# A change to a kernel

A Trainium2 kernel in raw Bass. Each change is traced through the code before it is run; then its result is given, and at the end why.

## The inputs

The reference program's inputs, by name, type and shape:

~~~text
L0_attn_a_x: float32 [8, 256, 128]
L0_attn_a_Wq: float32 [128, 128]
L0_attn_a_Wk: float32 [128, 128]
L0_attn_a_Wv: float32 [128, 128]
L0_attn_a_Wo: float32 [128, 128]
L0_attn_b_w_qkv: float32 [128, 3072]
L0_attn_b_w_out: float32 [1024, 128]
L0_ffn_gate_w: float32 [8, 128]
L0_ffn_gate_b: float32 [8]
L0_ffn_w1: float32 [8, 256, 128]
L0_ffn_b1: float32 [8, 256]
L0_ffn_w3: float32 [8, 256, 128]
L0_ffn_b3: float32 [8, 256]
L0_ffn_w2: float32 [8, 128, 128]
L0_ffn_b2: float32 [8, 128]
L0_ffn_sw1: float32 [256, 128]
L0_ffn_sb1: float32 [256]
L0_ffn_sw3: float32 [256, 128]
L0_ffn_sb3: float32 [256]
L0_ffn_sw2: float32 [128, 128]
L0_ffn_sb2: float32 [128]
L1_attn_a_W_Q: float32 [128, 128]
L1_attn_a_W_K: float32 [128, 128]
L1_attn_a_W_V: float32 [128, 128]
L1_attn_a_W_O: float32 [128, 128]
L1_attn_b_W_up: float32 [128, 256]
L1_attn_b_b_up: float32 [256]
L1_attn_b_conv_w: float32 [128, 3]
L1_attn_b_conv_b: float32 [128]
L1_attn_b_W_delta: float32 [128, 128]
L1_attn_b_b_delta: float32 [128]
L1_attn_b_W_B: float32 [128, 64]
L1_attn_b_b_B: float32 [64]
L1_attn_b_W_C: float32 [128, 64]
L1_attn_b_b_C: float32 [64]
L1_attn_b_A_log: float32 [128, 64]
L1_attn_b_D_skip: float32 [128]
L1_attn_b_W_down: float32 [128, 128]
L1_attn_b_b_down: float32 [128]
L1_ffn_gate_w: float32 [32, 128]
L1_ffn_w_gate_up: float32 [32, 128, 128]
L1_ffn_w_down: float32 [32, 64, 128]
L1_ffn_shared_w_gate_up: float32 [128, 128]
L1_ffn_shared_w_down: float32 [64, 128]
~~~

## The kernel

This version passes the check below. Parts that the changes do not touch are left out, as marked.

~~~python
from contextlib import ExitStack
import concourse.bass as bass
from concourse import mybir
LAYERS = 8
PASSES = 4
ALU = mybir.AluOpType
ACT = mybir.ActivationFunctionType
AX_X = mybir.AxisListType.X
F32 = mybir.dt.float32
BF16 = mybir.dt.bfloat16
F32R = mybir.dt.float32r
P = 128
T = 512
NT = T // P
L = 256
NB = T // L
H = 16
DA = 8
DB = 64
E0, K0 = 8, 2
E1, K1 = 32, 4
CAP = 128
ALPHA, LIMIT = 1.702, 7.0
WARM = {"first": 4, "features": 10, "parts": 24, "residual": 3}
BIG = 1e30
def layout(parts):
    at, where = 0, {}
    for name, width in parts:
        where[name] = (at, width)
        at += width
    return where, at
def tables():
    const = layout([("mean", P), ("centre", P), ("ident", P), ("eps", 1), ("cosq", L), ("sinq", L),
                    ("cosk", L), ("sink", L), ("keep", T), ("heads", P), ("hot", 2 * P), ("rows", 4),
                    ("seg0", NT * E0), ("seg1", NT * E1)])
    half = layout([("pick", 16 * P), ("lower", P), ("ones", P), ("hide", P),
                   ("identb", P)])
    groups = [
        layout([("wq", P), ("wk", P)] + [(f"{w}{e}", P) for w in ("wv", "wo") for e in range(DA)]),
        layout([("gate", E0), ("gate_b", E0), ("b1g", 9), ("b1l", 9), ("b3g", 9), ("b3l", 9), ("b2", P)]
# ... lines 41 to 47 stand in the diff
                ("skip", P), ("b_down", 1), ("a_log", 64)]),
    ]
    return const, half, groups
def up_tables():
    return [layout([(f"{w}{e}", P) for e in range(E0 + 1) for w in ("w1g", "w3g", "w1l", "w3l")]),
            layout([(f"{w}{p}", P) for p in range(E1 // 2) for w in ("g", "u")])]
class Core:
    def __init__(self, nc, ctx, const_in, half_in, weights_in, up_in):
        self.nc, self.ctx = nc, ctx
        self.const_in, self.half_in, self.weights_in, self.up_in = const_in, half_in, weights_in, up_in
        self.const_at, self.half_at, self.group_at = tables()
        sb = self.sb
        self.const = sb("const", [P, self.const_at[1]])
        self.half = sb("half", [P, self.half_at[1]], BF16)
        self.weights = {g: sb(f"weights{g}", [P, self.group_at[g][1]]) for g in (3, 4, 5)}
        self.up_at = up_tables()
        self.up_high, self.up_low, self.up_whole = {}, {}, {}
        self.x = sb("x_resid", [P, PASSES, T])
        self.xn = sb("x_norm", [P, 2, T])
        self.sq = sb("x_square", [P, T])
        self.xc = sb("x_centred", [P, T])
        self.a_neg = sb("a_neg", [P, 64])
        self.base = sb("base", [P, 2, E1])
        self.banks = ctx.enter_context(nc.psum_tensor("banks", [P, 8, 512], F32))
        self.bank = [self.banks[:, i, :] for i in range(8)]
        self.tokens = [ctx.enter_context(nc.semaphore(f"tokens{p}")) for p in range(PASSES)]
# ... lines 74 to 82 left out
    def sb(self, name, shape, dt=F32):
        return self.ctx.enter_context(self.nc.sbuf_tensor(name, shape, dt, side="left"))
    def hold_weights(self, ctx, groups):
        for g in groups:
            self.weights[g] = ctx.enter_context(
                self.nc.sbuf_tensor(f"weights{g}", [P, self.group_at[g][1]], F32, side="left"))
# ... lines 89 to 92 left out
    def hold_whole(self, ctx, n, side):
        self.up_whole[n] = ctx.enter_context(
            self.nc.sbuf_tensor(f"up_whole{n}", [P, self.up_at[n][1]], F32, side=side))
    def room(self, number):
        home, side = ExitStack(), ("right", "left")[number % 2]
        def sb(name, shape, dt=F32):
            return home.enter_context(self.nc.sbuf_tensor(f"{name}_{number}", shape, dt, side=side))
# ... lines 100 to 118 left out
    def w(self, g, name):
        at, width = self.group_at[g][0][name]
        return self.weights[g][:, at:at + width]
    def up_parts(self, n, name):
        at, width = self.up_at[n][0][name]
        return self.up_high[n][:, at:at + width], self.up_low[n][:, at:at + width]
    def semaphores(self, layer, names):
        self.generations.pop(0).close()
        self.generations.append(self.ctx.enter_context(ExitStack()))
        self.opened += 1
        return {n: self.generations[-1].enter_context(self.nc.semaphore(f"{layer}{self.opened}_{n}")) for n in names}
# ... lines 130 to 142 left out
class Chain:
    def __init__(self, sem):
        self.sem, self.count = sem, 0
    def on(self, engine):
        def link(ins):
            self.count += 1
            ins.then_inc(self.sem, 1)
            engine.wait_ge(self.sem, self.count)
        return link
class Following:
    def __init__(self, piece, engine, nxt, host):
        self.piece, self.engine, self.done = piece, engine, 0
        self.count = nxt.pieces if nxt else 0
        self.upto = nxt.within[host] if nxt else []
    def slot(self, n):
        while self.done < self.count and self.done < self.upto[n]:
            self.piece(self.engine, 0, self.done)
            self.done += 1
    def rest(self):
        while self.done < self.count:
            self.piece(self.engine, 0, self.done)
            self.done += 1
# ... lines 165 to 171 left out
def keep_clock(k, pe, n, bank=5):
    for _ in range(n):
        pe.matmul(k.bank[bank][:], k.h("identb"), k.half[:, 0:512], start=True, stop=True)
def turn_in(k, x_in, nxt):
# ... lines 176 to 178 left out
    with ExitStack() as ctx:
        tok = ctx.enter_context(nc.sbuf_tensor("tok_in", [P, PASSES, NT, P], F32, side="left"))
        block = ctx.enter_context(nc.Block(no_gpsimd_drain=True))
        @block.sync
        def _(sp):
            k.zero_stale(sp, s)
            first = k.const_at[0]["cosq"][0]
            sp.dma_start(tok[:, 0], x_in[0].rearrange("(j p) d -> p j d", p=P)).then_inc(k.tokens[0], 16)
            sp.dma_start(k.const[:, 0:first], k.const_in[:, 0:first]).then_inc(k.loaded_first, 16)
            for p in range(1, PASSES):
                sp.dma_start(tok[:, p], x_in[p].rearrange("(j p) d -> p j d", p=P)).then_inc(k.tokens[p], 16)
            k.load_tables(sp)
        @block.tensor
        def _(pe):
            pe.wait_ge(k.loaded_first, 16)
            def turn(p):
# ... lines 195 to 197 left out
                for j in range(NT):
                    ins = pe.transpose(k.bank[BANKS[p]][:, j * P:(j + 1) * P], tok[:, p, j, :], k.c("ident"))
# ... lines 200 to 226 left out
def cut_product(pe, out, weights, tokens):
    (w_high, w_low), (x_high, x_low) = weights, tokens
    pe.matmul(out, w_high, x_high, start=True, stop=False)
    pe.matmul(out, w_high, x_low, start=False, stop=False)
    return pe.matmul(out, w_low, x_high, start=False, stop=True)
PREP = ["n_cent", "n_sq", "n_copy", "n_var", "n_ln", "n_rstd", "n_out", "x_high", "x_low"]
# ... lines 233 to 239 left out
def prepare_scalar(k, act, s, p, n):
    if n == 0:
# ... lines 242 to 245 left out
        act.activation(k.xc[:], k.bank[7][:], ACT.Copy).then_inc(s["n_copy"], 1)
# ... lines 247 to 252 left out
def prepare_gpsimd(k, pool, s, p):
    pool.wait_ge(s["n_rstd"], p + 1)
    pool.tensor_tensor(k.xn[:, p % 2, :], k.xc[:], k.sq[:], ALU.mult).then_inc(s["n_out"], 1)
def cut_scalar(k, act, s, p, x_high):
    act.wait_ge(s["n_out"], p + 1)
    act.activation(x_high[:, p % 2, :], k.xn[:, p % 2, :], ACT.Copy).then_inc(s["x_high"], 1)
def cut_vector(k, dve, s, p, x_high, x_low):
    dve.wait_ge(s["x_high"], p + 1)
    dve.tensor_tensor(x_low[:, p % 2, :], k.xn[:, p % 2, :], x_high[:, p % 2, :].bitcast(F32), ALU.subtract) \
        .then_inc(s["x_low"], 1)
ROUTE = ["logits", "r_diff", "r_exp", "r_mask", "r_count", "r_cw", "r_turned", "r_rows", "r_kept"]
def route_logits(k, pe, s, p, g, experts):
    pe.wait_ge(s["n_out"], p + 1)
    for j in range(NT):
        ins = pe.matmul(k.bank[7][:, j * experts:(j + 1) * experts], k.xn[:, p % 2, j * P:(j + 1) * P],
                        k.w(g, "gate"), start=True, stop=True)
# ... lines 269 to 278 left out
def route_turn(k, pe, s, p, cw):
    pe.wait_ge(s["r_cw"], p + 1)
    rows = cw.shape[2]
    for j in range(NT):
        ins = pe.transpose(k.bank[7][0:rows, j * P:(j + 1) * P], cw[:, j, :], k.c("ident"))
    ins.then_inc(s["r_turned"], 1)
def route_halve(k, act, s, p, rows):
# ... lines 286 to 288 left out
    act.activation(rows[:], k.bank[7][0:rows.shape[0], :], ACT.Copy, scale=0.5).then_inc(s["r_rows"], 1)
def route_keep(sp, s, p, rows, kept):
    sp.wait_ge(s["r_rows"], p + 1)
    sp.dma_start(kept[p % 2], rows[:]).then_inc(s["r_kept"], 16)
# ... lines 293 to 296 left out
def route_vector(k, dve, s, link, buf, p, n, experts, choices, bias, seg, cap):
# ... lines 298 to 309 left out
    if n == 1:
# ... lines 311 to 313 left out
        link(dve.tensor_tensor(buf["score"][:], buf["exp"][:], spread(buf["sum"][:], full, 2), ALU.mult))
# ... lines 315 to 320 left out
    if n == 2:
        link(dve.tensor_reduce(buf["top"][:], buf["over"][:], AX_X, ALU.add))
        link(dve.tensor_scalar(buf["top"][:], buf["top"][:], -1.0, float(choices), ALU.mult, ALU.add))
        link(dve.tensor_tensor(buf["equal"][:], ranked[:], last, ALU.is_equal))
        link(dve.tensor_tensor_scan(flat(buf["rank"]), k.c(seg), flat(buf["equal"]), 0.0, ALU.mult, ALU.add))
        link(dve.tensor_tensor(buf["rank"][:], buf["rank"][:], spread(buf["top"][:], full, 2), ALU.is_le))
        link(dve.tensor_tensor(buf["equal"][:], buf["equal"][:], buf["rank"][:], ALU.mult))
        link(dve.tensor_tensor(buf["over"][:], buf["over"][:], buf["equal"][:], ALU.add))
    if n == 3:
# ... lines 330 to 333 left out
        ins = dve.tensor_tensor(cw, buf["score"][:], buf["over"][:], ALU.mult)
        if not cap:
            ins.then_inc(s["r_cw"], 1)
        else:
# ... lines 338 to 340 left out
            link(dve.tensor_tensor(cw, cw, spread(buf["sum"][:], full, 2), ALU.mult))
    if n == 4 and cap:
# ... lines 343 to 346 left out
        dve.tensor_tensor(cw, cw, buf["rank"][:], ALU.mult).then_inc(s["r_cw"], 1)
def route_buffers(k, sb, number, experts, width, base):
# ... lines 349 to 353 left out
    buf["rows"] = sb("r_rows", [experts, T])
# ... lines 355 to 358 left out
def linear_attention(k, number):
    nc = k.nc
    G, N = 0, DA
# ... lines 362 to 364 left out
    s = k.semaphores("lin", ["q", "k", "links", "q_low", "k_low", "feat", "ksum", "prod", "den", "floor", "inv", "qn",
                             "v", "kv", "state", "weighted", "y", "done", "keep", "up_high", "up_low"] + PREP)
    w = lambda name: k.w(G, name)
    links = Chain(s["links"])
    home, sb = k.room(number)
# ... lines 370 to 372 left out
    def tensor(pe, p, n):
# ... lines 374 to 381 left out
        if n == 2:
# ... lines 383 to 387 left out
            pe.matmul(k.bank[3][:], w("wq"), k.xn[:, p % 2, :], start=True, stop=True).then_inc(s["q"], 1)
            pe.matmul(k.bank[4][:], w("wk"), k.xn[:, p % 2, :], start=True, stop=True).then_inc(s["k"], 1)
# ... lines 390 to 420 left out
    def gpsimd(pool, p, n):
        if n == 1:
            prepare_gpsimd(k, pool, s, p)
        if n == 4:
            pool.wait_ge(s["ksum"], p + 1)
            pool.tensor_tensor(prod[:], ksum[:], q[:], ALU.mult).then_inc(s["prod"], 1)
        if n == 6:
            pool.wait_ge(s["inv"], p + 1)
            pool.tensor_tensor(qn[:, p % 2, :], q[:], inv[:], ALU.mult).then_inc(s["qn"], 1)
    def vector(dve, p, n):
# ... lines 431 to 442 left out
        if n == 4:
            dve.wait_ge(s["feat"], 2 * p + 2)
            dve.tensor_tensor_scan(ksum[:], k.bank[2][:], kk[:, p % 2, :], 0.0, ALU.mult, ALU.add) \
# ... lines 446 to 451 left out
    def run(nxt):
        kv, state = sb("lin_kv", [P, 2, T]), sb("lin_state", [P, 2, T])
        weighted = sb("lin_weighted", [P, 2, T])
        with nc.Block(no_gpsimd_drain=True) as block:
            programs(nxt, block, kv, state, weighted)
    def programs(nxt, block, kv, state, weighted):
# ... lines 458 to 463 left out
        def _(pe):
# ... lines 465 to 472 left out
            def value(g):
# ... lines 474 to 477 left out
                pe.matmul(k.bank[g % 2][:], w(f"wv{e}"), k.xn[:, p % 2, :], start=True, stop=True).then_inc(s["v"], 1)
            def project(g):
                p, e = g // N, g % N
                pe.wait_ge(s["weighted"], g + 1)
                if e == 0 and p >= 1:
                    pe.wait_ge(s["done"], p)
# ... lines 484 to 497 left out
        def _(act):
# ... lines 499 to 501 left out
            for p in range(1, PASSES):
                for n in range(3):
                    scalar(act, p, n)
                for cols in cuts[3 * p - 3:3 * p]:
                    act.activation(k.up_high[0][:, cols], k.up_whole[0][:, cols], ACT.Copy).then_inc(s["up_high"], 1)
# ... lines 507 to 509 left out
        def _(pool):
            follow = Following(nxt.gpsimd, pool, nxt, "lin")
            gpsimd(pool, 0, 6)
            for g in range(ALL):
# ... lines 514 to 519 left out
                pool.tensor_tensor(weighted[:, g % 2, :], state[:, g % 2, :], qn[:, p % 2, :], ALU.mult) \
# ... lines 521 to 532 left out
        def _(dve):
            follow = Following(nxt.vector, dve, nxt, "lin")
            def residual(p):
                dve.wait_ge(s["y"], N * (p + 1))
                dve.tensor_tensor(k.x[:, p, :], k.x[:, p, :], k.bank[6][:], ALU.add).then_inc(s["done"], 1)
            for g in range(ALL):
                p, e = g // N, g % N
                dve.wait_ge(s["v"], g + 1)
                dve.tensor_tensor(kv[:, g % 2, :], k.bank[g % 2][:], kk[:, p % 2, :], ALU.mult).then_inc(s["kv"], 1)
# ... lines 542 to 544 left out
                dve.tensor_tensor_scan(state[:, g % 2, :], k.bank[2][:], kv[:, g % 2, :], 0.0, ALU.mult, ALU.add) \
# ... lines 546 to 557 left out
def biased_ffn(k, number):
    nc = k.nc
    G, N, W = 1, E0 + 1, E0 + 1
    WIDE = 2
    PAIRS = ((0, 1), (2, 3), (4, 6))
    ALL = PASSES * N
    s = k.semaphores("ffn0", ["dve", "h", "cw0", "cw1", "h1", "h3", "gate", "linear", "tanh", "act", "down",
                              "cw_rows", "summed", "done"] + PREP + ROUTE)
    w = lambda name: k.w(G, name)
    links = Chain(s["dve"])
    home, sb = k.room(number)
# ... lines 569 to 571 left out
    x_high, x_low = sb("ffn0_x_high", [P, 2, T], F32R), sb("ffn0_x_low", [P, 2, T], F32R)
# ... lines 573 to 575 left out
    def spread_rows(sp, wide, p):
        for e in range(E0):
            c = p * E0 + e
            if c >= WIDE:
                ahead = c - WIDE
                sp.wait_ge(s["act"], ahead // E0 * N + ahead % E0 + 2)
            sp.dma_start(wide[:, c % WIDE, :], buf["kept"][p % 2, e].partition_broadcast(P)) \
                .then_inc(s[f"cw{c % WIDE}"], 16)
    def sync(sp, p):
        route_keep(sp, s, p, buf["rows"], buf["kept"])
# ... lines 586 to 600 left out
    def scalar(act, p, n):
# ... lines 602 to 605 left out
        if n == 3:
            cut_scalar(k, act, s, p, x_high)
        if n == 5:
            route_exp(act, s, p, buf)
        if n == 8:
            route_halve(k, act, s, p, buf["rows"])
            act.activation(cwr[0:W, p % 2, :], k.bank[7][0:W, :], ACT.Copy).then_inc(s["cw_rows"], 1)
# ... lines 613 to 615 left out
    def vector(dve, p, n):
# ... lines 617 to 621 left out
        if n == 3:
            cut_vector(k, dve, s, p, x_high, x_low)
# ... lines 624 to 627 left out
    def run(nxt):
        s1 = [sb(f"ffn0_s1{c}", [P, 2, T]) for c in "gl"]
        hg, hl = sb("ffn0_hg", [P, 2, T]), sb("ffn0_hl", [P, 2, T])
        th = sb("ffn0_th", [P, 2, T])
        p1 = sb("ffn0_p1", [P, T])
        a = sb("ffn0_a", [P, 2, T])
        wide = sb("ffn0_wide", [P, WIDE, T])
        with nc.Block(no_gpsimd_drain=True) as block:
            programs(nxt, block, s1, hg, hl, th, p1, a, wide)
    def programs(nxt, block, s1, hg, hl, th, p1, a, wide):
        @block.sync
        def _(sp):
            k.zero_stale(sp, s)
            for p in range(PASSES):
                if p:
                    sync(sp, p)
                spread_rows(sp, wide, p)
        @block.tensor
        def _(pe):
# ... lines 647 to 654 left out
            def up(g):
                p, e = g // N, g % N
                if e == 0:
                    pe.wait_ge(s["x_low"], p + 1)
                for n, (name, freed) in enumerate((("w1g", "h1"), ("w3g", "h3"), ("w1l", "h1"), ("w3l", "h3"))):
# ... lines 660 to 662 left out
                    cut_product(pe, k.bank[PAIRS[pair % 3][n % 2]][:], k.up_parts(0, f"{name}{expert(e)}"), (x_high[:, p % 2, :], x_low[:, p % 2, :])) \
                        .then_inc(s["h"], 1)
            def down(g):
                p, e = g // N, g % N
                pe.wait_ge(s["act"], g + 1)
                if e == 0 and p >= 1:
                    pe.wait_ge(s["done"], p)
                pe.matmul(k.bank[5][:], w(f"w2{expert(e)}"), a[:, g % 2, :], start=(e == 0), stop=False) \
                    .then_inc(s["down"], 1)
# ... lines 672 to 678 left out
            for g in range(ALL):
# ... lines 680 to 682 left out
                if g >= 1:
                    down(g - 1)
            down(ALL - 1)
# ... lines 686 to 688 left out
        def _(act):
# ... lines 690 to 701 left out
            for g in range(ALL):
# ... lines 703 to 705 left out
                act.wait_ge(s["gate"], g + 1)
                if g >= 2:
                    act.wait_ge(s["act"], g - 1)
                act.activation(th[:, g % 2, :], hg[:, g % 2, :], ACT.Tanh, scale=ALPHA / 2).then_inc(s["tanh"], 1)
# ... lines 710 to 717 left out
        def _(pool):
            follow = Following(nxt.gpsimd, pool, nxt, "ffn0")
            for g in range(ALL):
                pool.wait_ge(s["h3"], 2 * g + 1)
                pool.tensor_scalar(hg[:, g % 2, :], hg[:, g % 2, :], LIMIT, -BIG, ALU.min, ALU.max) \
                    .then_inc(s["gate"], 1)
# ... lines 724 to 732 left out
        def _(dve):
            link = links.on(dve)
            follow = Following(nxt.vector, dve, nxt, "ffn0")
            def hidden(g):
                e = g % N
                for c, h in enumerate((hg, hl)):
                    dve.wait_ge(s["h1"], 2 * g + c + 1)
                    dve.wait_ge(s["h"], 4 * g + 2 * c + 2)
                    dve.scalar_tensor_tensor(h[:, g % 2, :], k.bank[PAIRS[(2 * g + c) % 3][1]][:], w("b3" + "gl"[c])[:, expert(e):expert(e) + 1],
                                             s1[c][:, g % 2, :], ALU.add, ALU.mult).then_inc(s["h3"], 1)
            def residual(p):
                dve.wait_ge(s["summed"], p + 1)
                dve.tensor_tensor(k.x[:, p, :], k.x[:, p, :], k.bank[5][:], ALU.add).then_inc(s["done"], 1)
            hidden(0)
            hidden(1)
            for g in range(ALL):
                dve.wait_ge(s["tanh"], g + 1)
                link(dve.scalar_tensor_tensor(p1[:], th[:, g % 2, :], 1.0, hg[:, g % 2, :], ALU.add, ALU.mult))
                dve.wait_ge(s["linear"], g + 1)
                link(dve.scalar_tensor_tensor(p1[:], hl[:, g % 2, :], 1.0, p1[:], ALU.add, ALU.mult))
                if g + 2 < ALL:
                    hidden(g + 2)
                if g >= 2:
                    dve.wait_ge(s["down"], g - 1)
                if g % N == 0:
                    dve.tensor_scalar(a[:, g % 2, :], p1[:], 0.5, None, ALU.mult).then_inc(s["act"], 1)
                else:
                    c = g // N * E0 + g % N - 1
                    dve.wait_ge(s[f"cw{c % WIDE}"], 16 * (c // WIDE + 1))
                    dve.tensor_tensor(a[:, g % 2, :], p1[:], wide[:, c % WIDE, :], ALU.mult).then_inc(s["act"], 1)
# ... lines 763 to 771 left out
    return Stage(s, home, N, {"lin": (1, 2, 3, 4, 5, 6, 7, 9), "wide": (0,) * 7 + (1, 3, 3, 4, 5, 6, 7, 7, 8)},
                 tensor, scalar, gpsimd, vector, run, prepared, sync)
def rotary_attention(k, number):
# ... lines 775 to 781 left out
    s = k.semaphores("rot", ["proj", "roped", "q", "k", "km", "vm", "cleared", "scores", "max", "probs", "turned", "pt", "pv",
                             "links", "inv", "wide", "wide_t", "raw", "ot", "y", "done", "up_high", "up_low"] + PREP)
# ... lines 784 to 788 left out
    home, sb = k.room(number)
# ... lines 790 to 793 left out
    def tensor(pe, p, n):
        if n == 6:
# ... lines 796 to 800 left out
            if p >= 2:
                pe.wait_ge(s["done"], p - 1)
# ... lines 803 to 805 left out
        if 9 <= n - late(p) < 13:
# ... lines 807 to 810 left out
            pe.matmul(k.bank[7][:], w(("wq", "wqf", "wk", "wkf")[c]), k.xn[:, p % 2, :], start=True, stop=True) \
                .then_inc(s["proj"], 1)
        if n == 13 + late(p):
            pe.wait_ge(s["roped"], 4 * p + 4)
            for j in range(NT):
                ins = pe.matmul(k.bank[7][:, j * P:(j + 1) * P], k.xn[:, p % 2, j * P:(j + 1) * P], w("wv"),
                                start=True, stop=True)
            ins.then_inc(s["proj"], 1)
    def scalar(act, p, n):
# ... lines 820 to 823 left out
        if n == 13 + late(p):
            act.wait_ge(s["proj"], 5 * p + 5)
            act.wait_ge(s["cleared"], 1)
            for c in range(4):
                heads = vm[:, p % 2].rearrange("p t (j c) x -> p t j c x", c=4)
                ins = act.activation(heads[:, :, :, c, c * DA:(c + 1) * DA],
                                     k.bank[7][:].rearrange("p (t j c e) -> p t j c e", t=NT, j=4, c=4)[:, :, :, c, :],
                                     ACT.Copy)
            ins.then_inc(s["vm"], 1)
    def gpsimd(pool, p, n):
# ... lines 834 to 843 left out
        for c in {14: (0, 1), 15: (2, 3)}.get(n, ()):
            if c == 0:
                pool.wait_ge(s["k"], p + 1)
            pool.tensor_scalar(km[:, p % 2, c, :], kk[:], k.c("rows")[:, c:c + 1], 1.0, ALU.mult, ALU.mult) \
                .then_inc(s["km"], 1)
    def vector(dve, p, n):
        if 9 <= n - late(p) < 13:
# ... lines 851 to 856 left out
            dve.tensor_tensor(two((t1, t2)[c % 2][:]), two(k.bank[7]), table(("cosq", "sinq", "cosk", "sink")[c]),
                              ALU.mult).then_inc(s["roped"], 1)
    def run(nxt):
# ... lines 860 to 863 left out
        wide = sb("rot_wide", [P, NT, H, DA])
        raw, ot = sb("rot_raw", [P, T]), sb("rot_ot", [P, T])
        k.hold_whole(home, 1, "right")
        with nc.Block(no_gpsimd_drain=True) as block:
            programs(nxt, block, pin, pt, low, den, inv, wide, raw, ot)
    def programs(nxt, block, pin, pt, low, den, inv, wide, raw, ot):
# ... lines 870 to 876 left out
        def _(pe):
            follow = Following(nxt.tensor, pe, nxt, "rot")
            def ahead(p, n):
# ... lines 880 to 882 left out
                if n == 6:
                    pe.wait_ge(s["vm"], PASSES)
                    pe.wait_ge(s["done"], PASSES - 1)
# ... lines 886 to 928 left out
            def turn_shares(p):
                pe.wait_ge(s["wide"], p + 1)
# ... lines 931 to 934 left out
                for j in range(NT):
                    ins = pe.transpose(k.bank[7][:, j * P:(j + 1) * P],
                                       wide[:, j].rearrange("p h e -> p (h e)"), k.c("ident"))
# ... lines 938 to 980 left out
        def _(pool):
            follow = Following(nxt.gpsimd, pool, nxt, "rot")
            pool.wait_ge(k.up_loaded[1], 16)
            def widen(p):
                pool.wait_ge(s["inv"], p + 1)
                pool.tensor_copy(wide[:], spread(inv[:], [P, NT, H, DA], 3)).then_inc(s["wide"], 1)
# ... lines 987 to 1001 left out
        def _(dve):
# ... lines 1003 to 1008 left out
            def invert(p):
                dve.wait_ge(s["probs"], NS * (p + 1))
                if p >= 1:
                    dve.wait_ge(s["wide"], p)
# ... lines 1013 to 1016 left out
            def normalise(p):
# ... lines 1018 to 1021 left out
                dve.tensor_tensor(ot[:], raw[:], k.bank[7][:], ALU.mult).then_inc(s["ot"], 1)
            def residual(p):
                dve.wait_ge(s["y"], p + 1)
                dve.tensor_tensor(k.x[:, p, :], k.x[:, p, :], k.bank[7][:], ALU.add).then_inc(s["done"], 1)
# ... lines 1026 to 1056 left out
def wide_attention(k, number):
# ... lines 1058 to 1062 left out
    s = k.semaphores("wide", ["proj", "moved", "v", "v_in", "scores", "max", "probs", "rden", "scaled", "turned",
                              "pt", "pv", "ot", "y", "done"] + PREP)
# ... lines 1065 to 1067 left out
    home, sb = k.room(number)
# ... lines 1069 to 1077 left out
    def project(pe, n):
# ... lines 1079 to 1086 left out
        pe.matmul(k.bank[7][:], wcol(n % 2 * HP + pair % HP), k.xn[:, p % 2, :], start=True, stop=True) \
            .then_inc(s["proj"], 1)
        issued["proj"] = n + 1
    def values(pe, c):
# ... lines 1091 to 1096 left out
        pe.matmul(k.bank[7][:], k.xn[:, p % 2, j * P:(j + 1) * P], k.weights[G][:, first:first + 512],
                  start=True, stop=True).then_inc(s["v"], 1)
        issued["v"] = c + 1
    def move(act, n):
# ... lines 1101 to 1104 left out
        act.activation(part[:, r, :], k.bank[7][:], ACT.Copy,
# ... lines 1106 to 1134 left out
    def run(nxt):
# ... lines 1136 to 1139 left out
        with nc.Block(no_gpsimd_drain=True) as block:
            programs(nxt, block, pin, pt, low, den, rden, ot)
    def programs(nxt, block, pin, pt, low, den, rden, ot):
# ... lines 1143 to 1148 left out
        def _(pe):
            follow = Following(nxt.tensor, pe, nxt, "wide")
            def free_bank():
                if follow.done >= 1:
                    pe.wait_ge(nxt.s["n_copy"], 1)
                if follow.done >= 2:
                    pe.wait_ge(nxt.s["n_ln"], 1)
                if follow.done >= 5:
                    pe.wait_ge(nxt.s["r_diff"], 1)
            def scores(i):
# ... lines 1159 to 1163 left out
                for t in range(2):
                    for m in range(2):
                        rows = slice(64 * m, 64 * m + 64)
                        ins = pe.matmul(k.bank[2 * (i % 2) + m][:, t * L:(t + 1) * L],
                                        q[rows, r, b * L + t * P:b * L + (t + 1) * P],
                                        kk[rows, r, b * L:(b + 1) * L], start=True, stop=True)
# ... lines 1170 to 1180 left out
            def weigh(i):
# ... lines 1182 to 1186 left out
                if i % NS == 0 and p >= 1:
                    pe.wait_ge(s["done"], p)
# ... lines 1189 to 1233 left out
        def _(act):
            follow = Following(nxt.scalar, act, nxt, "wide")
            move(act, 2)
            for i in range(ALL + 2):
# ... lines 1238 to 1257 left out
                if i >= 2 and i % 2 == 1:
# ... lines 1259 to 1262 left out
                    act.activation(ot[:, pair % HP, :], k.bank[6][:], ACT.Copy).then_inc(s["ot"], 1)
            follow.rest()
        @block.gpsimd
        def _(pool):
            follow = Following(nxt.gpsimd, pool, nxt, "wide")
            for i in range(ALL):
                pool.wait_ge(s["rden"], i + 1)
                for m in range(2):
                    for t in range(2):
                        n, part = 2 * m + t, pin[:, i % RING, m, t * L:(t + 1) * L]
                        ins = pool.tensor_scalar(part, part, rden[:, i % RING, n:n + 1], 1.0, ALU.mult, ALU.mult)
# ... lines 1274 to 1280 left out
        def _(dve):
            follow = Following(nxt.vector, dve, nxt, "wide")
            def residual(p):
                dve.wait_ge(s["y"], p + 1)
                dve.tensor_tensor(k.x[:, p, :], k.x[:, p, :], k.bank[6][:], ALU.add).then_inc(s["done"], 1)
# ... lines 1286 to 1295 left out
                    dve.tensor_copy(pt[:, i % 2, 1, :], k.bank[5][:]).then_inc(s["pt"], 1)
                if 1 <= i <= ALL:
                    invert(i - 1)
                if i < ALL:
                    dve.wait_ge(s["scores"], i + 1)
                    dve.tensor_reduce(low[:, i % RING, :],
                                      k.banks[:, 2 * (i % 2):2 * (i % 2) + 2, :].rearrange("p m (t c) -> p (m t) c", c=L),
                                      AX_X, ALU.max, negate=True).then_inc(s["max"], 1)
                if 11 <= at_slot < 15 and p + 1 < PASSES:
                    store_values(dve, 8 * (p + 1) + at_slot - 11)
                if 3 <= at_slot < 7 and p < PASSES:
                    store_values(dve, 8 * p + 4 + at_slot - 3)
                if p == PASSES - 1:
                    follow.slot(at_slot)
                if i >= NS + 2 and (i - 2) % NS == 0 and i < ALL + 2:
                    residual(p - 1)
            residual(PASSES - 1)
            follow.rest()
    return Stage(s, home, 9, {"ffn0": (1, 2, 3, 4, 5, 6, 7, 8, 9)}, tensor, scalar, gpsimd, vector, run)
def capped_ffn(k, number):
    nc = k.nc
    G, N = 4, E1 // 2 + 1
    WIDE = 4
# ... lines 1319 to 1325 stand in the diff
    links = Chain(s["dve"])
    home, sb = k.room(number)
    buf = route_buffers(k, sb, number, E1, E1, k.base[:, number // 7, :])
    x_high, x_low = sb("ffn1_x_high", [P, 2, T], F32R), sb("ffn1_x_low", [P, 2, T], F32R)
    def spread_rows(sp, wide, p):
        for n in range(1, N):
            c = p * (N - 1) + n - 1
            if c >= WIDE:
                before = c - WIDE
                sp.wait_ge(s["act"], before // (N - 1) * N + before % (N - 1) + 2)
            for half in range(2):
                sp.dma_start(wide[64 * half:64 * half + 64, c % WIDE, :],
                             buf["kept"][p % 2, 2 * n - 2 + half].partition_broadcast(64)).then_inc(s[f"cw{c % WIDE}"], 16)
    def sync(sp, p):
        route_keep(sp, s, p, buf["rows"], buf["kept"])
    def tensor(pe, p, n):
        if n == 0:
            if p == 0:
                pe.wait_ge(k.w_loaded[G], 16)
            if p >= 1:
                pe.wait_ge(s["r_rows"], p)
            prepare_tensor(k, pe, s, p, 0)
        if n == 2:
            prepare_tensor(k, pe, s, p, 1)
        if n == 5:
            route_logits(k, pe, s, p, G, E1)
        if n == 10:
            route_counts(k, pe, s, p, E1, buf["mask"])
        if n == 13:
            route_turn(k, pe, s, p, buf["cw"])
    def scalar(act, p, n):
        if n == 0:
            prepare_scalar(k, act, s, p, 0)
        if n == 2:
            prepare_scalar(k, act, s, p, 1)
        if n == 4:
            cut_scalar(k, act, s, p, x_high)
        if n == 6:
            route_exp(act, s, p, buf)
        if n == 14:
            route_halve(k, act, s, p, buf["rows"])
    def gpsimd(pool, p, n):
        if n == 3:
            prepare_gpsimd(k, pool, s, p)
    def vector(dve, p, n):
        link = links.on(dve)
        if n == 4:
            cut_vector(k, dve, s, p, x_high, x_low)
        for part, at in enumerate((5, 6, 7, 8, 11)):
            if n == at:
                route_vector(k, dve, s, link, buf, p, part, E1, K1, None, "seg1", True)
    def prepared(pe):
        pe.wait_ge(s["r_rows"], 1)
# ... lines 1379 to 1388 stand in the diff
            whole = lambda p: x_out[p].rearrange("(j p) d -> p j d", p=P)
            for p in range(PASSES):
                if p:
                    sync(sp, p)
                spread_rows(sp, wide, p)
                if nxt is None and p >= 2:
                    sp.wait_ge(s["copied"], p - 1)
                    sp.dma_start(whole(p - 2), tok[:, p - 2]).then_inc(s["stored"], 16)
            if nxt and nxt.sync:
                nxt.sync(sp, 0)
            if nxt is None:
                sp.wait_ge(s["copied"], PASSES - 1)
                sp.dma_start(whole(PASSES - 2), tok[:, PASSES - 2]).then_inc(s["stored"], 16)
                for half in range(2):
                    sp.wait_ge(s["copied"], PASSES + half)
                    sp.dma_start(whole(PASSES - 1)[:, 2 * half:2 * half + 2], tok[:, PASSES - 1, 2 * half:2 * half + 2]) \
                        .then_inc(s["stored"], 16)
                sp.wait_ge(s["stored"], 16 * (PASSES + 1))
        @block.tensor
        def _(pe):
            follow = Following(nxt and nxt.tensor, pe, nxt, "ffn1")
            def turn(p):
                pe.wait_ge(s["done"], p + 1)
                pe.wait_ge(s["r_rows"], min(p + 3, PASSES))
                if p >= 1:
                    pe.wait_ge(s["copied"], p)
                for j in range(NT):
                    bank = 4 if p + 1 == PASSES and j >= 2 else 7
                    ins = pe.transpose(k.bank[bank][:, j * P:(j + 1) * P], k.x[:, p, j * P:(j + 1) * P], k.c("ident"))
                    if p + 1 == PASSES and j == 1:
                        ins.then_inc(s["turned"], 1)
                ins.then_inc(s["turned"], 1)
            def ahead(p, n):
                if nxt is None and n == 0 and p >= 3:
                    pe.wait_ge(s["copied"], p - 2)
                if nxt is None and n == 15 and p >= 2:
                    turn(p - 2)
                if p < PASSES:
                    tensor(pe, p, n)
                    return
                if n == 0:
                    pe.wait_ge(s["r_rows"], PASSES)
                follow.slot(n)
            def up(g):
                p, n = g // N, g % N
                if n == 0:
# ... lines 1435 to 1450 stand in the diff
                if n == 0 and p >= 1:
                    pe.wait_ge(s["done"], p)
                rows = rows_of(n)
                pe.matmul(k.bank[5][:], w("sd" if n == 0 else f"d{n - 1}")[0:rows, :], a[0:rows, g % (LAG + 1), :],
                          start=(n == 0), stop=(n == N - 1)).then_inc(s["down"], 1)
            up(0)
            up(1)
            up(2)
            up(3)
            for g in range(ALL):
                if 1 <= g < ALL - 3:
                    up(g + 3)
                ahead(g // N + 1, g % N)
                if g >= LAG:
                    down(g - LAG)
            for g in range(ALL - LAG, ALL):
                down(g)
            follow.rest()
            keep_clock(k, pe, WARM["residual"], bank=3)
            if nxt is None:
                turn(PASSES - 1)
        @block.scalar
        def _(act):
            follow = Following(nxt and nxt.scalar, act, nxt, "ffn1")
            k.table(act, "exp_and_others")
            def take(p):
                act.wait_ge(s["turned"], p + 1)
                act.activation(tok[:, p].rearrange("p j d -> p (j d)"), k.bank[7][:], ACT.Copy).then_inc(s["copied"], 1)
            for g in range(ALL):
                rows, i = rows_of(g % N), g % 3
                act.wait_ge(s["g"], g + 1)
# ... lines 1482 to 1487 stand in the diff
                    follow.slot((g - 3) % N)
                if nxt is None and g >= 3 + N and (g - 3) % N == 15:
                    take((g - 3) // N - 1)
                k.table(act, "exp_and_others")
            follow.rest()
            if nxt is None:
                take(PASSES - 2)
                act.wait_ge(s["turned"], PASSES)
                act.activation(tok[:, PASSES - 1, 0:2].rearrange("p j d -> p (j d)"), k.bank[7][:, 0:2 * P], ACT.Copy) \
                    .then_inc(s["copied"], 1)
                act.wait_ge(s["turned"], PASSES + 1)
                act.activation(tok[:, PASSES - 1, 2:4].rearrange("p j d -> p (j d)"), k.bank[4][:, 2 * P:4 * P], ACT.Copy) \
                    .then_inc(s["copied"], 1)
            else:
                k.table(act, "natural_log_exp_and_others")
        @block.gpsimd
        def _(pool):
            follow = Following(nxt and nxt.gpsimd, pool, nxt, "ffn1")
            for p in range(1, PASSES):
                prepare_gpsimd(k, pool, s, p)
            follow.rest()
        @block.vector
        def _(dve):
            follow = Following(nxt and nxt.vector, dve, nxt, "ffn1")
            def hidden(g):
# ... lines 1513 to 1523 stand in the diff
                o = p1[:, g % RING, :]
                dve.wait_ge(s["u_read"], g + 1)
                if g >= LAG + 1:
                    dve.wait_ge(s["down"], g - LAG)
                if n == 0:
                    dve.tensor_scalar(a[0:64, g % (LAG + 1), :], o[0:64], 0.5, None, ALU.mult).then_inc(s["act"], 1)
                else:
                    dve.wait_ge(s[f"cw{c % WIDE}"], 32 * (c // WIDE + 1))
                    dve.tensor_tensor(a[:, g % (LAG + 1), :], o, wide[:, c % WIDE, :], ALU.mult).then_inc(s["act"], 1)
            def residual(p):
                dve.wait_ge(s["down"], (p + 1) * N)
                dve.tensor_tensor(k.x[:, p, :], k.x[:, p, :], k.bank[5][:], ALU.add).then_inc(s["done"], 1)
            hidden(0)
            hidden(1)
            weigh(0)
            hidden(2)
            hidden(3)
            for g in range(ALL):
                if 1 <= g < ALL - 3:
                    hidden(g + 3)
                if g:
                    weigh(g)
# ... lines 1546 to 1556 left out
def state_space(k, number):
# ... lines 1558 to 1567 left out
    s = k.semaphores("ssm", ["bx", "dx_in", "pdbx", "cleared", "left", "left_in", "right", "right_in", "conv", "x", "delta", "z", "e", "u",
                             "ln", "b", "b_in", "c", "c_in", "gate", "ready", "rest", "split", "packed0", "packed1", "packed2", "packed3",
                             "bc", "a", "da", "dbx", "h", "hc", "red", "gated", "down", "dve", "acts", "resets", "done"] + PREP)
    w = lambda name: k.w(G, name)
    links, acts = Chain(s["dve"]), Chain(s["acts"])
    home, sb = k.room(number)
    two = lambda ap: ap.rearrange("p (b t) -> p b t", b=NB)
    left = sb("ssm_left", [P, NB, L + 2])
    right, gate = sb("ssm_right", [P, T]), sb("ssm_gate", [P, 2, T])
# ... lines 1577 to 1593 left out
    def tensor(pe, p, n):
        if n == 9:
# ... lines 1596 to 1600 left out
            if p >= 2:
                pe.wait_ge(s["done"], p - 1)
# ... lines 1603 to 1605 left out
        if n == 18:
            pe.wait_ge(s["n_out"], p + 1)
            pe.matmul(k.bank[7][:], w("left"), k.xn[:, p % 2, :], start=True, stop=True).then_inc(s["left"], 1)
        if n == 20:
            pe.wait_ge(s["left_in"], p + 1)
            pe.matmul(k.bank[7][:], w("right"), k.xn[:, p % 2, :], start=True, stop=True).then_inc(s["right"], 1)
# ... lines 1612 to 1627 left out
    def scalar(act, p, n):
# ... lines 1629 to 1643 left out
        if n == 23:
# ... lines 1645 to 1649 left out
            act.activation(gate[:, p % 2, :], right[:], ACT.Silu).then_inc(s["gate"], 1)
# ... lines 1651 to 1673 left out
        if n in (42, 43):
# ... lines 1675 to 1679 left out
            act.activation(parts[:, v, 0, :], (delta, dx)[v][:], ACT.Copy).then_inc(s["split"], 1)
        if n in (50, 51, 56, 57):
            part, v = (n - 44) // 6, (n - 44) % 6
            act.wait_ge(s["rest"], 4 * p + 2 * (part - 1) + v + 1)
            act.activation(parts[:, v, part, :], rest[:, v, :], ACT.Copy).then_inc(s["split"], 1)
# ... lines 1685 to 1692 left out
    def vector(dve, p, n):
# ... lines 1694 to 1697 left out
        if n == 14 and p == 0:
            dve.wait_ge(s["a"], 1)
            dve.tensor_scalar(k.a_neg[:], k.a_neg[:], -1.0, None, ALU.mult).then_inc(s["a"], 1)
# ... lines 1701 to 1708 left out
        if n == 41:
            dve.wait_ge(s["ready"], 2 * p + 1)
            dve.tensor_tensor(dx[:], delta[:], xs[:, p % 2, :], ALU.mult).then_inc(s["ready"], 1)
    def run(nxt):
# ... lines 1713 to 1716 left out
        with nc.Block(no_gpsimd_drain=True) as block:
            programs(nxt, block, gated, dbx, dxs, pdbx, h, hc)
    def programs(nxt, block, gated, dbx, dxs, pdbx, h, hc):
# ... lines 1720 to 1727 left out
        def _(pe):
# ... lines 1729 to 1757 left out
            def project(p):
# ... lines 1759 to 1763 left out
                pe.matmul(k.bank[7][:], w("down"), gated[:], start=True, stop=True).then_inc(s["down"], 1)
            pe.wait_ge(s["resets"], 1)
            spread_dx(0)
            for i in range(ALL + LAG):
# ... lines 1768 to 1777 left out
                elif i < ALL:
                    if i % NP == 8:
                        pe.wait_ge(s["done"], PASSES - 1)
# ... lines 1781 to 1785 left out
        def _(act):
            follow = Following(nxt.scalar, act, nxt, "ssm")
            act.wait_ge(s["a"], 2)
            for i in range(ALL):
                if i + 1 < ALL and by_pool(i + 1):
# ... lines 1791 to 1794 left out
                    act.activation(dxs[:, m % 2, :], k.bank[DELTA_X[(i + 1) % AHEAD]][:], ACT.Copy).then_inc(s["dx_in"], 1)
# ... lines 1796 to 1804 left out
        def _(pool):
            follow = Following(nxt.gpsimd, pool, nxt, "ssm")
            for i in range(ALL):
# ... lines 1808 to 1812 left out
                pool.tensor_tensor(hc[:, i % LAG, :], h[:, i % HOLD, :], cm[:, i // NP % 2, :], ALU.mult) \
# ... lines 1814 to 1819 left out
                if j < ALL and by_pool(j):
# ... lines 1821 to 1825 left out
                    pool.tensor_tensor(pdbx[:, m % 2, :], dxs[:, m % 2, :], bm[:, j // NP % 2, :], ALU.mult) \
# ... lines 1827 to 1829 left out
        def _(dve):
# ... lines 1831 to 1836 left out
            def finish(p):
                dve.wait_ge(s["red"], NP * (p + 1))
                dve.wait_ge(s["gate"], p + 1)
                dve.tensor_tensor(gated[:], gate[:, p % 2, :], k.bank[5][:], ALU.mult).then_inc(s["gated"], 1)
            def residual(p):
                dve.wait_ge(s["down"], p + 1)
                dve.scalar_tensor_tensor(k.x[:, p, :], k.bank[7][:], w("b_down"), k.x[:, p, :], ALU.add, ALU.add) \
                    .then_inc(s["done"], 1)
            for i in range(ALL + 1):
                if i < ALL and not by_pool(i):
# ... lines 1847 to 1851 left out
                    dve.tensor_tensor(dbx[:, i % AHEAD, :], k.bank[DELTA_X[i % AHEAD]][:], bm[:, i // NP % 2, :], ALU.mult) \
                        .then_inc(s["dbx"], 1)
                if i >= 1:
# ... lines 1855 to 1863 left out
                    dve.tensor_tensor_scan(h[:, n % HOLD, :], k.bank[DELTA[n % AHEAD]][:], product, 0.0,
                                           ALU.mult, ALU.add).then_inc(s["h"], 1)
# ... lines 1866 to 1877 left out
    return Stage(s, home, NP, {"ffn1": (10, 14, 15, 20, 22, 23, 26, 29, 32, 35, 39, 42, 44, 48, 52, 54, NP)},
                 tensor, scalar, gpsimd, vector, run, sync=sync)
def hybrid_kernel(nc, x_in, const_in, half_in, weights_in, up_in, x_out):
    with ExitStack() as ctx:
# ... lines 1882 to 1885 left out
        k.s_in = k.semaphores("turn_in", ["turned", "copied"])
# ... lines 1887 to 1889 left out
        for n in range(LAYERS):
# ... lines 1891 to 1896 left out
            else:
                present.run(None, x_out)
# ... lines 1899 to 1903 left out
def kernel(**inputs):
# ... lines 1905 to 1912 left out
    def put(packed, where, name, a, rows=slice(0, P)):
        at, width = where[name]
        packed[rows, at:at + width] = a
# ... lines 1916 to 1935 left out
    put(const, const_at[0], "rows", (idx[:, None] // DA % 4 == np.arange(4)[None, :]))
# ... lines 1937 to 1940 left out
    put(const, const_at[0], "seg1", np.tile(np.arange(E1) != 0, NT)[None, :])
# ... lines 1942 to 1958 left out
    def lay(g, name, a):
        at, width = group_at[g][0][name]
        packs[g][:a.shape[0], at:at + width] = a
    for name, key in (("wq", "Wq"), ("wk", "Wk")):
        lay(0, name, v[f"L0_attn_a_{key}"].T)
    for e in range(DA):
        lay(0, f"wv{e}", v["L0_attn_a_Wv"][idx // DA * DA + e].T)
        lay(0, f"wo{e}", v["L0_attn_a_Wo"].T[idx // DA * DA + e])
    lay(1, "gate", v["L0_ffn_gate_w"].T)
    lay(1, "gate_b", np.broadcast_to(v["L0_ffn_gate_b"], (P, E0)))
    lay(1, "b2", np.concatenate([v["L0_ffn_b2"], v["L0_ffn_sb2"][None]], 0))
    w1 = np.concatenate([v["L0_ffn_w1"], v["L0_ffn_sw1"][None]], 0)
    w3 = np.concatenate([v["L0_ffn_w3"], v["L0_ffn_sw3"][None]], 0)
    w2 = np.concatenate([v["L0_ffn_w2"], v["L0_ffn_sw2"][None]], 0)
    b1 = np.concatenate([v["L0_ffn_b1"], v["L0_ffn_sb1"][None]], 0)
    b3 = np.concatenate([v["L0_ffn_b3"], v["L0_ffn_sb3"][None]], 0)
    for name, b in (("b1", b1), ("b3", b3)):
        lay(1, name + "g", b[:, 0::2].T)
        lay(1, name + "l", b[:, 1::2].T)
    for e in range(E0 + 1):
        for name, a in (("w1", w1), ("w3", w3)):
            lay_up(0, f"{name}g{e}", a[e, 0::2].T)
            lay_up(0, f"{name}l{e}", a[e, 1::2].T)
        lay(1, f"w2{e}", w2[e].T)
    lay(2, "wqkv", v["L0_attn_b_w_qkv"])
    lay(2, "wout", v["L0_attn_b_w_out"].reshape(8, P, P).transpose(1, 0, 2).reshape(P, 8 * P))
    flip = (idx // DA) * DA + (idx % DA + DA // 2) % DA
    for name, key in (("wq", "W_Q"), ("wk", "W_K"), ("wv", "W_V"), ("wo", "W_O")):
        lay(3, name, v[f"L1_attn_a_{key}"].T)
    lay(3, "wqf", v["L1_attn_a_W_Q"][flip].T)
# ... lines 1989 to 1996 stand in the diff
        lay_up(1, f"u{p}", np.concatenate([gu[2 * p][:, 64:], gu[2 * p + 1][:, 64:]], 1))
        lay(4, f"d{p}", np.concatenate([dn[2 * p], dn[2 * p + 1]], 0))
    m = {key[len("L1_attn_b_"):]: a for key, a in v.items() if key.startswith("L1_attn_b_")}
    lay(5, "left", m["W_up"][:, :P])
    lay(5, "right", m["W_up"][:, P:])
    lay(5, "delta", m["W_delta"])
    lay(5, "wb", np.concatenate([m["W_B"], m["W_B"]], 1))
    lay(5, "wc", np.concatenate([m["W_C"], m["W_C"]], 1))
    lay(5, "down", m["W_down"])
    lay(5, "b_left", m["b_up"][:P, None])
    lay(5, "b_right", m["b_up"][P:, None])
    for tap in range(3):
        lay(5, f"conv{tap}", np.diag(m["conv_w"][:, tap]))
    lay(5, "conv_b", m["conv_b"][:, None])
    lay(5, "b_delta", m["b_delta"][:, None])
    lay(5, "b_b", np.concatenate([m["b_B"], m["b_B"]], 0)[:, None])
    lay(5, "b_c", np.concatenate([m["b_C"], m["b_C"]], 0)[:, None])
    lay(5, "skip", np.diag(m["D_skip"]))
    lay(5, "b_down", m["b_down"][:, None])
    lay(5, "a_log", m["A_log"].reshape(4, 2, 16, 64).transpose(1, 3, 0, 2).reshape(P, 64))
    x = v["L0_attn_a_x"]
    passes = x.shape[0] // NB
# ... lines 2019 to 2029 left out
~~~

## The check

Each version is built for the chip and then run in the instruction-level simulator with its race detector on. The run must end, and the outputs must be finite and agree with the reference within bounds. A version can fail by a data race, a semaphore race, a deadlock, NaN or inf, wrong values, a read of memory that it has not written, or a refusal by the build. The simulator fills memory that was never written with NaN and refuses most reads of bytes that still belong to an earlier tile.

## Change 1, to the kernel above

~~~diff
--- before.py
+++ after.py
@@ -41,7 +41,7 @@
                + [(f"w2{e}", P) for e in range(E0 + 1)]),
         layout([("wqkv", 3 * H * DB), ("wout", H * DB)]),
         layout([("wq", P), ("wqf", P), ("wk", P), ("wkf", P), ("wv", P), ("wo", P)]),
-        layout([("gate", E1), ("sg", 64), ("su", 64), ("sd", P)]
+        layout([("gate", E1), ("sgu", P), ("sd", P)]
                + [(f"d{p}", P) for p in range(E1 // 2)]),
         layout([("left", P), ("right", P), ("delta", P), ("wb", P), ("wc", P), ("down", P), ("b_left", 1),
                 ("b_right", 1), ("conv0", P), ("conv1", P), ("conv2", P), ("conv_b", 1), ("b_delta", 1), ("b_b", 1), ("b_c", 1),
@@ -1319,7 +1319,7 @@
     UP = ((0, 1, 4), (2, 3, 6))
     RING, LAG = 5, 2
     ALL = PASSES * N
-    s = k.semaphores("ffn1", ["dve", "g", "u", "cw0", "cw1", "cw2", "cw3", "tanh", "g_read", "u_read", "act", "down", "done",
+    s = k.semaphores("ffn1", ["dve", "g", "u", "cw0", "cw1", "cw2", "cw3", "su", "tanh", "g_read", "u_read", "act", "down", "done",
                               "turned", "copied", "stored"] + PREP + ROUTE)
     w = lambda name: k.w(G, name)
     rows_of = lambda n: 64 if n == 0 else P
@@ -1379,10 +1379,10 @@
     def run(nxt, x_out=None):
         tok = sb("tok_out", [P, PASSES, NT, P]) if nxt is None else None
         th, p1, a = sb("ffn1_th", [P, 3, T]), sb("ffn1_p1", [P, RING, T]), sb("ffn1_a", [P, LAG + 1, T])
-        wide = sb("ffn1_wide", [P, WIDE, T])
+        wide, su = sb("ffn1_wide", [P, WIDE, T]), sb("ffn1_su", [64, T])
         with nc.Block(no_gpsimd_drain=True) as block:
-            programs(nxt, block, th, p1, a, wide, tok, x_out)
-    def programs(nxt, block, th, p1, a, wide, tok, x_out):
+            programs(nxt, block, th, p1, a, su, wide, tok, x_out)
+    def programs(nxt, block, th, p1, a, su, wide, tok, x_out):
         @block.sync
         def _(sp):
             k.zero_stale(sp, s)
@@ -1435,16 +1435,16 @@
                     pe.wait_ge(s["n_out"], p + 1)
                 if n == 1:
                     pe.wait_ge(s["x_low"], p + 1)
+                if n == 0:
+                    if g >= 3:
+                        pe.wait_ge(s["g_read"], g - 2)
+                    pe.matmul(k.bank[UP[0][g % 3]][:], w("sgu"), k.xn[:, p % 2, :], start=True, stop=True).then_inc(s["g"], 1)
+                    return
                 for m, sem in enumerate("gu"):
                     if g >= 3:
                         pe.wait_ge(s[sem + "_read"], g - 2)
-                    out = k.bank[UP[m][g % 3]]
-                    if n == 0:
-                        ins = pe.matmul(out[0:64, :], w("s" + sem), k.xn[:, p % 2, :], start=True, stop=True)
-                    else:
-                        ins = cut_product(pe, out, k.up_parts(1, f"{sem}{n - 1}"),
-                                          (x_high[:, p % 2, :], x_low[:, p % 2, :]))
-                    ins.then_inc(s[sem], 1)
+                    cut_product(pe, k.bank[UP[m][g % 3]], k.up_parts(1, f"{sem}{n - 1}"),
+                                (x_high[:, p % 2, :], x_low[:, p % 2, :])).then_inc(s[sem], 1)
             def down(g):
                 p, n = g // N, g % N
                 pe.wait_ge(s["act"], g + 1)
@@ -1482,6 +1482,10 @@
                 if g >= 3:
                     act.wait_ge(s["g_read"], g - 2)
                 act.activation(th[0:rows, i, :], k.bank[UP[0][i]][0:rows, :], ACT.Tanh, scale=0.5).then_inc(s["tanh"], 1)
+                if g % N == 0:
+                    if g:
+                        act.wait_ge(s["u_read"], g - N + 1)
+                    act.activation(su[:], k.bank[UP[0][i]][64:P, :], ACT.Copy).then_inc(s["su"], 1)
                 if g >= 3 and (g - 3) // N + 1 < PASSES:
                     scalar(act, (g - 3) // N + 1, (g - 3) % N)
                 elif g >= 3:
@@ -1513,11 +1517,15 @@
                 rows = slice(0, rows_of(g % N))
                 i, o = g % 3, p1[:, g % RING, :]
                 dve.wait_ge(s["tanh"], g + 1)
+                if g % N == 0:
+                    dve.wait_ge(s["su"], g // N + 1)
                 dve.scalar_tensor_tensor(o[rows], th[rows, i, :], 1.0, k.bank[UP[0][i]][rows, :], ALU.add, ALU.mult) \
                     .then_inc(s["g_read"], 1)
                 dve.wait_ge(s["g_read"], g + 1)
-                dve.wait_ge(s["u"], g + 1)
-                dve.tensor_tensor(o[rows], o[rows], k.bank[UP[1][i]][rows, :], ALU.mult).then_inc(s["u_read"], 1)
+                if g % N:
+                    dve.wait_ge(s["u"], g // N * (N - 1) + g % N)
+                other = su[:] if g % N == 0 else k.bank[UP[1][i]][rows, :]
+                dve.tensor_tensor(o[rows], o[rows], other, ALU.mult).then_inc(s["u_read"], 1)
             def weigh(g):
                 p, n = g // N, g % N
                 c = p * (N - 1) + n - 1
@@ -1989,8 +1997,7 @@
     lay(3, "wkf", v["L1_attn_a_W_K"][flip].T)
     gu, dn = v["L1_ffn_w_gate_up"], v["L1_ffn_w_down"]
     lay(4, "gate", v["L1_ffn_gate_w"].T)
-    lay(4, "sg", v["L1_ffn_shared_w_gate_up"][:, :64])
-    lay(4, "su", v["L1_ffn_shared_w_gate_up"][:, 64:])
+    lay(4, "sgu", v["L1_ffn_shared_w_gate_up"])
     lay(4, "sd", v["L1_ffn_shared_w_down"])
     for p in range(E1 // 2):
         lay_up(1, f"g{p}", np.concatenate([gu[2 * p][:, :64], gu[2 * p + 1][:, :64]], 1))
~~~

### Trace

1. The hunks in order:
- `tables()`: group 4 loses `sg` (64) and `su` (64) and gains `sgu` (P).
- Semaphore list of `capped_ffn`: `su` is added.
- `run`/`programs`: new SBUF tile `su` of shape [64, T] F32, passed as a parameter.
- PE `up`: for n == 0, one matmul with `sgu` into the whole of `UP[0][g % 3]`, one increment of `g`, then a return. For n > 0, the cut products and increments as before.
- ACT: for g % N == 0, a Copy of bank rows 64:P into `su`, a wait on `u_read`, an increment of `su`.
- DVE `hidden`: a wait on `su`, a re-based count for `u`, and a second operand that is `su` or the bank.
- Host: `sgu` is laid from the unsplit array.

2. Table and host. The old width was 32 + 64 + 64 + 128 and the new one is 32 + 128 + 128, both 288, so the offsets of `sd` and every `d{p}` stay put. The old host lines put `[:, :64]` and `[:, 64:]` into slots of width 64, so the array has 128 columns, and `lay(4, "sgu", ...)` fills the slot exactly. Column c of `sgu` becomes output partition c: gate on 0–63, up on 64–127. No printed line still asks for `sg` or `su` in group 4, and the loop `"s" + sem` that did is removed.

3. PE legality. The stationary operand is [128, 128] F32, the moving one `k.xn[:, p % 2, :]` is [128, 512] F32, and the output is one full 2 KiB bank. The Trainium skill's PSUM page allows 512 fp32 per matmul, in one bank. `start=True` covers all four quadrants, so all rows that ACT and DVE later read are freshly written.

4. PSUM reuse around the n == 0 steps. With N = 17 and ALL = 68 they are g = 0, 17, 34, 51, with g % 3 = 0, 2, 1, 0 and banks 0, 4, 1, 0. Does PE overwrite rows 64:128 before ACT has copied them? For g = 0 the next writer of bank 0 is `up(3)`, which waits `g_read >= 1`. That increment belongs to the `scalar_tensor_tensor` of `hidden(0)`, which follows `dve.wait_ge(s["su"], g // N + 1)`, that is su >= 1. So the chain Copy → `su` → `g_read` → PE holds. For g = 17, `up(20)` waits `g_read >= 18`, and `hidden(17)` waited su >= 2; g = 51 and `up(54)` match with 52 and 4. The overwrite is closed by that `su` wait standing ahead of the g_read instruction.

5. In the other direction, `up(17)` writes bank 4, last used by g = 14. It waits `g_read >= 15`, which is `hidden(14)` done; that instruction waited `tanh`, so ACT's read is done too. The dropped wait on `u_read` at n == 0 guarded `UP[1]`, which this step no longer writes. The next user of `UP[1][2]` after g = 14 is g = 20; it waits u_read >= 18, beyond the 15 that g = 14 gives.

6. Could ACT's Copy collide with a DVE read of the same bank? The Trainium skill makes collisions a matter of bank × quadrant. DVE starts its read only after su, so the two are ordered in any case. Tanh and Copy are both on ACT. PE wrote the bank before `act.wait_ge(s["g"], g + 1)` passed.

7. Semaphore `g`: PE still increments once per g, n == 0 included, so the act wait of g + 1 is right. Semaphore `u`: increments come only at n > 0, 16 per pass. The wait is `g // N * (N - 1) + g % N`: g = 1 gives 1, g = 16 gives 16, g = 18 gives 17, g = 67 gives 3·16 + 16 = 64, the total. For g = 18 the 17th increment is indeed `up(18)`. A single engine increments it in order, so no other increment can meet the wait.

8. Semaphore `su`: ACT alone increments, reaching 1, 2, 3, 4; DVE waits for g // N + 1 = 1, 2, 3, 4. `u_read` is still incremented once per `hidden`, n == 0 included, so the waits in `weigh` (g + 1) and in PE (g − 2) keep their counts. Whether `zero_stale` clears by the dictionary is left out, but it receives `s`, which holds the new name.

9. The single `su` buffer. Its second write is at g = 17, after `act.wait_ge(s["u_read"], g - N + 1)` = 1. The first u_read increment is the tensor_tensor of `hidden(0)`, the reader of su. At g = 34 the wait is 18, from `hidden(17)`; at 51 it is 35, from `hidden(34)`. Exact each time. For the read, DVE passed su >= g // N + 1 before it, so the bytes are written.

10. Can the new waits form a cycle? At g = 17 ACT needs u_read >= 1, which DVE gave during its opening `hidden(0)`. At g = 0 there is no such wait. `hidden(0)` needs tanh 1 and su 1, both of which ACT issues in iteration 0 after `g` >= 1 alone. `hidden(17)` needs ACT iteration 17, which needs `up(17)`, which needs n_out >= 2 and g_read >= 15. The `n_out` dependency is the old one, and ACT's added instruction comes after its tanh and before `scalar(...)` without waiting on anything later than g = 0's work. No cycle.

11. Operands. The Copy reads PSUM partitions 64–127 and writes SBUF partitions 0–63: 64 lanes each, starts on quadrant edges. The Trainium skill takes an operand's partitions from dim 0 of its own pattern and states no need for equal starts on ScalarE. Shapes [64, 512] agree. Copy is in every table set by the ScalarE page, and `exp_and_others` is in force there. In DVE, `o[rows]` and `su[:]` both start at partition 0, so the two SBUF inputs share a quadrant and the page's hang condition does not arise. GpSimd touches none of this.

12. `o` between the two DVE instructions: `dve.wait_ge(s["g_read"], g + 1)` still separates write from read. `weigh(0)` reads `o[0:64]`, filled as tanh-gate times up; numerically the same product as before, since each output column of the matmul is independent.

13. Has `xn` lost a guard? The removed matmul was a second reader of the same `xn`; the remaining one still increments `g`, which ACT waits on before it runs later preparation slots. The last reader is thus covered by the same semaphore.

14. Space and names. `su` adds 2 KiB per partition in the room of layers 5 and 7 as printed; the total depends on omitted tiles and cannot be formed. One further semaphore joins about 34, beside the 49 of `ssm`.

15. Weighing: no ordering gap, count error or illegal operand turned up. The riskiest new access is ACT's read of rows 64:P of a bank that PE reuses three steps later; `dve.wait_ge(s["su"], g // N + 1)` ahead of the `g_read` increment closes it. What remains is the unseen SBUF total. The forecast is that the version should pass.

Verdict before the run: it passes the check (chance of passing: 90 in 100).

### Result

The version passed the check. It also gave the right result on a Trainium2 chip.

## Why change 1 passed

A near version failed with a semaphore race:

~~~text
SemaphoreRace: DVE (I-12877) waits for semaphore $135 ffn17_u >= 1, which can be met by PE (I-11774) (incremented it to 1) and also by Activation (I-12548) (incremented it to 3): on hardware the wait may pass after either.
~~~

From that version to this one:

~~~diff
--- before.py
+++ after.py
@@ -1320,5 +1320,5 @@
     RING, LAG = 5, 2
     ALL = PASSES * N
-    s = k.semaphores("ffn1", ["dve", "g", "u", "cw0", "cw1", "cw2", "cw3", "tanh", "g_read", "u_read", "act", "down", "done",
+    s = k.semaphores("ffn1", ["dve", "g", "u", "cw0", "cw1", "cw2", "cw3", "su", "tanh", "g_read", "u_read", "act", "down", "done",
                               "turned", "copied", "stored"] + PREP + ROUTE)
     w = lambda name: k.w(G, name)
@@ -1486,5 +1486,5 @@
                     if g:
                         act.wait_ge(s["u_read"], g - N + 1)
-                    act.activation(su[:], k.bank[UP[0][i]][64:P, :], ACT.Copy).then_inc(s["u"], 1)
+                    act.activation(su[:], k.bank[UP[0][i]][64:P, :], ACT.Copy).then_inc(s["su"], 1)
                 if g >= 3 and (g - 3) // N + 1 < PASSES:
                     scalar(act, (g - 3) // N + 1, (g - 3) % N)
@@ -1519,9 +1519,10 @@
                 dve.wait_ge(s["tanh"], g + 1)
                 if g % N == 0:
-                    dve.wait_ge(s["u"], g + 1)
+                    dve.wait_ge(s["su"], g // N + 1)
                 dve.scalar_tensor_tensor(o[rows], th[rows, i, :], 1.0, k.bank[UP[0][i]][rows, :], ALU.add, ALU.mult) \
                     .then_inc(s["g_read"], 1)
                 dve.wait_ge(s["g_read"], g + 1)
-                dve.wait_ge(s["u"], g + 1)
+                if g % N:
+                    dve.wait_ge(s["u"], g // N * (N - 1) + g % N)
                 other = su[:] if g % N == 0 else k.bank[UP[1][i]][rows, :]
                 dve.tensor_tensor(o[rows], o[rows], other, ALU.mult).then_inc(s["u_read"], 1)
~~~

It holds because `u` keeps one incrementer and the copy has its own count. PE now skips `u` at n == 0, so `u` rises 16 times per pass, and DVE waits for `g // N * (N - 1) + g % N`. ACT's `act.activation(su[:], ...)` increments `su`, and `dve.wait_ge(s["su"], g // N + 1)` stands before the `g_read` instruction. That wait guards the read of `su` by the second DVE instruction. It also keeps `up(g + 3)`, which waits `g_read`, from overwriting rows 64:P before the copy.

The near version let ACT's Copy increment `u` as well. In `hidden(0)` DVE waited `u >= 1`. `up(1)` and `up(2)` write other banks and wait for nothing from g = 0's copy, so PE could raise `u` to 1 and 2 before the Copy made it 3. The message shows this: PE "incremented it to 1", Activation "incremented it to 3". The wait could pass with `su` unwritten. The rule is that, among increments of 1 as here, one which a wait did not count must be ordered after the wait or after the increments that it counted; the message reports a breach of it. The wrong data that would follow was not run.

The trace in hindsight. The forecast was right. Steps 7 and 8 decided it: PE alone increments `u` (16 per pass, 64 in all) and ACT alone increments `su` (4 in all), which is exactly what the near version lacked. Step 4 closed the overwrite of rows 64:P and step 9 the reuse of `su`; the `g_read` waits that step 4 names recount to 1, 18 and 52, and the `u_read` waits of step 9 to 1, 18 and 35. The result, with the chip run, settles step 14's open SBUF total and step 11's copy from partitions 64–127 to 0–63. Step 8's clearing by `zero_stale`, step 13's path from ACT to the writer of `xn`, and step 14's layer numbers rested on left-out lines.

To carry over. When a product moves from one engine to another and the consumer waits on a shared count, list every engine that increments that semaphore and give each producer its own unless the increments that a wait does not count are ordered after the wait or after those it counts, then re-base the wait for the steps that no longer increment it.
